# A change to a kernel

A Trainium2 kernel in raw Bass. Each change is traced through the code before it is run; then its result is given, and at the end why.

## The kernel

This version passes the check below. Parts that the changes do not touch are left out, as marked.

~~~python
import concourse.bass as bass
from concourse import mybir
from contextlib import ExitStack
F32 = mybir.dt.float32
F32R = mybir.dt.float32r
ALU = mybir.AluOpType
ACT = mybir.ActivationFunctionType
AX = mybir.AxisListType
P = 128
D = 512
KT = D // P
HEADS = 16
HD = D // HEADS
# ... lines 14 to 16 left out
HALF = 512
# ... lines 18 to 25 left out
NU = len(UNITS)
# ... lines 27 to 39 left out
FIRST_PART = {qt: i for i, parts in enumerate(SLOTS) for qt, k0, _, _ in parts if qt >= 4 and k0 == 0}
# ... lines 41 to 43 left out
NORM_ROWS = {(6, 1): 0, (6, 4): 1, (6, 7): 2, (7, 1): 3, (7, 4): 4, (7, 7): 5, (8, 2): 6, (8, 6): 7}
OUT_TILES = {5: {2: 0, 6: 1}, 6: {2: 2, 6: 3}, 7: {2: 4, 6: 5}, 8: {2: 6, 6: 7}}
ROWS = {(9, 4): (0, 0), (9, 8): (0, 1), (10, 4): (0, 2), (10, 8): (0, 3), (11, 2): (1, 0), (11, 4): (1, 1), (11, 8): (1, 2), (12, 4): (1, 3)}
# ... lines 47 to 59 stand in the diff
FOLD_RING = 4
BLOCK_IN, STAT_LEFT, NORM_LEFT, CROSS_LEFT, CAST_LEFT = 7, 6, 5, 2, 1
TURNS, HADS = [(4, 6), (3, 2), (3, 4), (3, 6)], [(1, 1), (1, 3), (1, 5), (1, 7)]
# ... lines 63 to 68 left out
def side_work(H, heads):
# ... lines 70 to 80 left out
        for place, key in enumerate([("max", 1, i) for i in range(NS)] + [("max", 2, i) for i in range(NS)]):
# ... lines 82 to 88 left out
    if H - n + HEADS < heads:
# ... lines 90 to 92 left out
        if n == KV_STEP:
            units[2].insert(0, ("kv", b + 1, 0))
            units[5].insert(0, ("kv", b + 1, 1))
            units[8].append(("v", b + 1))
    for kind in ("across", "along"):
        for i, (_, at, u) in enumerate(f for f in FOLDS if f[0] == kind):
            if at == left:
                ends[u].append((kind, i))
    for kind, where in (("turn", TURNS), ("had", HADS)):
        for k, (at, u) in enumerate(where):
            if at == left:
# ... lines 104 to 112 stand in the diff
    for H in range(B * HEADS):
        begin, units, ends = side_work(H, B * HEADS)
        order += begin + [key for u in range(NU) for key in units[u] + ends[u]]
    return {key: place for place, key in enumerate(order)}
class Chain:
    def __init__(self, engine, sem):
        self.engine, self.sem, self.base, self.n = engine, sem, 0, 0
    def link(self, instruction):
        self.n += 1
        instruction.then_inc(self.sem, 1)
        self.engine.wait_ge(self.sem, self.base + self.n)
def program(nc, io, B, S):
    TT = S // P
    assert S == 2 * HALF and TT == 8 and B > 1
    x1_dram = nc.dram_tensor("x1_dram", (B, TT, P, D), F32).ap()
    gains_dram = nc.dram_tensor("gains_dram", (2, B, D), F32).ap()
    inverse_dram = nc.dram_tensor("inverse_sums_dram", (4, S), F32).ap()
    qw_dram = nc.dram_tensor("qw_split_dram", (GROUPS, P, 2, KT, P), F32).ap()
# ... lines 131 to 134 left out
    with ctx:
        def sem(name):
            return ctx.enter_context(nc.semaphore(name))
        def place(stack, name, shape, dt=F32):
            return stack.enter_context(nc.sbuf_tensor(name, shape, dt))
        banks = ctx.enter_context(nc.psum_tensor("banks", [P, 8, HALF], F32))
        K = dict(
            ident=place(ctx, "ident", [P, P]), had=place(ctx, "hadamard", [P, P], F32R),
            mod=place(ctx, "mod", [P, 4, KT, B]), eps=place(ctx, "eps", [P, 1]), scratch=place(ctx, "scratch", [P, 1]),
            su=place(ctx, "signs", [P, KT + FT]), sug=place(ctx, "scale_upgate", [P, 2, FT]),
        )
        with ExitStack() as s:
            A = dict(
                ht=place(s, "h_t_split", [P, 2, KT, S], F32R), x=place(s, "x", [P, TT, D]),
                kvw=place(s, "kvw_split", [P, 2, KT, P], F32R), kv=place(s, "kv", [P, S]),
# ... lines 150 to 154 left out
                x1xr=place(s, "x1_and_residual", [P, 4, D]), ga=place(s, "gain_row", [P, D]),
# ... lines 156 to 158 left out
                sums=place(s, "sums", [P, 2, S // HD]), st6=place(s, "ln_stats", [P, TT, 6]), mv=place(s, "ln_mean_var", [P, TT, 2]),
                rs=place(s, "ln_rstd", [P, 3, TT]),
# ... lines 161 to 169 left out
        with ExitStack() as s:
            place(s, "under_q_split", [P, 2 * KT * S + TT * D + 2 * KT * P + S + 2 * S + 2 * KT * P + 2 * HALF + HALF])
            Z = dict(q_split=place(s, "q_weights_split", [P, 2, KT, D], F32R))
# ... lines 173 to 193 left out
def layer_norm_statistics(nc, dve, chain, T, b, t):
    dve.wait_ge(T["x_in"][t], 16 * (b + 1))
    tiles = len(T["x_in"])
    last = nc.vector.bn_stats(T["st6"][:, t, :], T["x"][:, t, :])
    if t == tiles - 1:
        chain.link(last)
        for n in range(tiles):
            last = nc.vector.bn_aggr(T["mv"][:, n, :], T["st6"][:, n, :])
        last.then_inc(T["stats_ready"], 1)
def layer_norm_deviations(nc, act, T, eps, b):
    act.wait_ge(T["stats_ready"], b + 1)
    nc.scalar.activation(T["rs"][:, 0, :], T["mv"][:, :, 1], ACT.Sqrt, bias=eps[:]).then_inc(T["sd_ready"], 1)
def layer_norm_inverses(nc, dve, chain, T, b):
    rs = T["rs"]
    dve.wait_ge(T["sd_ready"], b + 1)
    chain.link(nc.vector.reciprocal(rs[:, 1, :], rs[:, 0, :]))
    nc.vector.scalar_tensor_tensor(out=rs[:, 2, :], in0=T["mv"][:, :, 0], scalar=-1.0, in1=rs[:, 1, :],
                                   op0=ALU.mult, op1=ALU.mult).then_inc(T["rs_ready"], 1)
def layer_norm_rows(nc, act, T, b, t, done="xn_ready"):
    act.wait_ge(T["rs_ready"], b + 1)
    nc.scalar.activation(T["x"][:, t, :], T["x"][:, t, :], ACT.Identity, bias=T["rs"][:, 2, t:t + 1],
                         scale=T["rs"][:, 1, t:t + 1]).then_inc(T[done], 1)
def phase(nc, io, dram, B, S, sem, banks, K, A, W, Z, F):
    TT = S // P
    ALL = B * HEADS
    BLOCKS = B * S // HALF
    STEPS = BLOCKS * FT
    x1_dram, gains_dram, inverse_dram, qw_dram = dram["x1"], dram["gains"], dram["inverse"], dram["qw"]
# ... lines 222 to 228 stand in the diff
    ht, pr, qw, qb, qs, qst, kv, m1, nm, mr = (A[n] for n in ("ht", "pr", "qw", "qb", "qs", "qst", "kv", "m1", "nm", "mr"))
    oraw, sums, og4, ot, x1xr, masked_scores = (A[n] for n in ("oraw", "sums", "og4", "ot", "x1xr", "masked_scores"))
    x, x_in, xn_ready = T["x"], T["x_in"], T["xn_ready"]
    og, on = og4[:, 0:3, :], og4[:, 3, :]
    x1, xr = x1xr[:, 0:2, :], x1xr[:, 2:4, :]
# ... lines 234 to 236 left out
    up_bank, gate_bank, acc = banks[:, 0:2, :], banks[:, 2:4, :], banks[:, 4:8, :]
    def lent(buffer, first, k, n):
        return buffer[:, first:first + k * n].rearrange("p (k n) -> p k n", k=k)
# ... lines 240 to 258 stand in the diff
    ht_lo, kst_ready = sem("ht_lo"), sem("kst_ready")
    qw_in, q_hi = sem("qw_in"), sem("q_hi")
    q_loaded = [sem(f"q_loaded{n}") for n in range(4)]
    m_loaded = [sem(f"m_loaded{n}") for n in range(4)]
    side_full, side_free = ([sem(f"{name}{n}") for n in range(SLOTS_SIDE)] for name in ("side_full", "side_free"))
    nm_ready, scored, exped, masked = sem("nm_ready"), sem("scored"), sem("exped"), sem("masked")
    sums_inverted, inverse_out, inverse_in = sem("sums_inverted"), sem("inverse_out"), sem("inverse_in")
    pv_done, o_copied = sem("pv_done"), [sem("o_copied0"), sem("o_copied1")]
    gathered, group_taken = [sem("gathered0"), sem("gathered1")], sem("group_taken")
    group_scaled, group_hi, group_normed = sem("group_scaled"), sem("group_hi"), sem("group_normed")
    dve_step = sem("dve_step")
    small_in, had_ready = sem("ffn_small_in"), sem("had_ready")
    across_in, raw_in, again_in = sem("across_in"), [sem(f"raw_in{n}") for n in range(FOLD_RING)], [sem(f"again_in{n}") for n in range(FOLD_RING)]
    fold_hi, fold_out = sem("fold_hi"), [sem(f"fold_out{n}") for n in range(2)]
    fx1_in, stats2_ready, sd2_ready, xn2_ready = sem("x1_in"), sem("stats2_ready"), sem("sd2_ready"), sem("xn2_ready")
    turned, h2_ready, crossed, hb_hi, hb_lo = sem("turned"), sem("h2_ready"), sem("crossed"), sem("hb_hi"), sem("hb_lo")
    had_done, ht2_hi, ht2_lo = sem("had_done"), sem("ht2_hi"), sem("ht2_lo")
    ug_in, d_in = [sem(f"ug_in{n}") for n in range(UG_RING)], [sem(f"d_in{n}") for n in range(D_RING)]
    ug_cast, ug_ready, ug_done, silu_ready = sem("ug_cast"), sem("ug_ready"), sem("ug_done"), sem("silu_ready")
# ... lines 278 to 293 left out
    with nc.Block() as block:
        @block.sync
        def _(sp):
# ... lines 297 to 309 left out
            def gather(H):
# ... lines 311 to 318 left out
                for half in range(2):
                    sp.dma_start(og[j * HD:(j + 1) * HD, 2 * half, :], oraw[2 * half * HD:(2 * half + 1) * HD, H % 2, :]).then_inc(gathered[H % 2], 16)
            def spread_inverses(G):
                sp.wait_ge(sums_inverted, G + 1)
                sp.dma_start(inverse_dram.rearrange("j (t q) -> (j t) q", q=S // HD), sums[:, 0, :]).then_inc(inverse_out, 16)
# ... lines 324 to 328 left out
            def load_residual(b, t):
                if b * TT + t >= 2:
                    sp.wait_ge(x1_ready, b * TT + t - 1)
                sp.dma_start(xr[:, t % 2, :], io["x"][b, t]).then_inc(xr_in[t % 2], 16)
            def load_gains(b):
# ... lines 334 to 340 stand in the diff
                sp.dma_start(x1_dram[b, t], x1[:, t % 2, :]).then_inc(x1_out[t % 2], 16)
                if t + 2 < TT:
                    load_residual(b, t + 2)
            def load_rows(b, t):
                for k in range(KT):
                    side_taken(sp, ("rows", b - 1, 1, k))
                sp.dma_start(x[:, t, :], io["x"][b, t]).then_inc(x_in[t], 16)
            def load_block(blk):
# ... lines 349 to 351 left out
                if h == 0:
                    for n in range(2):
                        sp.wait_ge(x1_out[n], 16 * (b + 1) * TT // 2)
# ... lines 355 to 372 left out
            def network(g):
# ... lines 374 to 385 left out
                if g == FT - 1:
                    sp.wait_ge(x1_ready, B * TT)
                    sp.dma_start(gbw[:], gains_dram[1:2].to_broadcast([P, B, D])).then_inc(gbw_in, 16)
            def step(H):
# ... lines 390 to 400 left out
                    fetch_group(begin[0][1] + 1)
                if ALL - H == BLOCK_IN:
# ... lines 403 to 411 stand in the diff
                    load_residual(b - 1, 1)
                if b:
                    for t in OUT_TILES.get(n, {}).values():
                        store_tile(b - 1, t)
                if b == 0 and n < TT // 2 and B > 1:
                    for t in (2 * n, 2 * n + 1):
                        load_rows(1, t)
                if n >= KV_STEP and b + 2 < B:
                    for t in range(3 * (n - KV_STEP), min(TT, 3 * (n - KV_STEP) + 3)):
# ... lines 421 to 424 left out
                if left == AHEAD + 1:
                    for i in range(NS - SLOTS_SIDE, NS):
                        side_taken(sp, ("max", ALL - 1, i))
# ... lines 428 to 439 stand in the diff
                    sp.dma_start(kv_raw[:, :, r * HD:(r + 1) * HD], io["kwT"].rearrange("(k p) n -> p k n", p=P)).then_inc(kvw_in, 16)
                sp.dma_start(kv_raw[:, :, 96:P], io["vwT"].rearrange("(k p) n -> p k n", p=P)).then_inc(kvw_in, 16)
                sp.dma_start(qb[:], io["qb"][0]).then_inc(qw_in, 16)
                load_part(2)
                for r in range(3):
# ... lines 445 to 464 stand in the diff
                sp.wait_ge(qw_out, 16 * GROUPS)
                fetch_group(1)
# ... lines 467 to 488 left out
        def _(act):
            def modulate(key):
# ... lines 491 to 494 left out
                if i >= 2:
                    act.wait_ge(ht_lo, b * 2 * KT + i - 1)
                r = side_filled(act, key)
                nc.scalar.activation(kv[:, i % 2 * HALF:(i % 2 + 1) * HALF], side[:, r, :], ACT.Identity,
                                     bias=mod[:, 0, k, b:b + 1], scale=mod[:, 1, k, b:b + 1]).then_inc(side_free[r], 1)
            def keys_values(key):
# ... lines 501 to 506 stand in the diff
                r = side_filled(act, key)
                nc.scalar.activation(vs[:, key[1] % 2, :, 0:HD], side[:, r, 0:TT * HD].rearrange("p (t d) -> p t d", t=TT),
                                     ACT.Copy).then_inc(side_free[r], 1)
            def queries(key):
# ... lines 511 to 514 left out
                nc.scalar.activation(qs[:, 0, h * HALF:(h + 1) * HALF], side[:, r, :], ACT.Identity, bias=qb[:]).then_inc(q_hi, 1)
            def max_rows(key):
                r = side_filled(act, key)
                nc.scalar.activation(mr[:, key[1] % 2, :], side[0:16, r, 0:P], ACT.Copy).then_inc(side_free[r], 1)
            def load_fold(kind, i):
                if kind == "across":
                    if i == 0:
                        act.wait_ge(kst_ready, 2 * B)
                        act.dma_start(across[:], io["across"]).then_inc(across_in, 16)
                    act.dma_start(raw[:, i % FOLD_RING, :], io["w_down"].rearrange("(q j) n -> j q n", j=FT)[i]).then_inc(raw_in[i % FOLD_RING], 16)
# ... lines 525 to 556 left out
            def turn(nb, k, bank):
                b = nb // 2
                ins = nc.scalar.activation(hs[:, k, :], bank, ACT.Identity, bias=mod[:, 2, k, b:b + 1], scale=mod[:, 3, k, b:b + 1])
# ... lines 560 to 562 left out
            def deviations(nb):
# ... lines 564 to 599 left out
            def side_step(keys):
                for key in keys:
                    if key[0] == "rows":
                        modulate(key)
                    elif key[0] in ("across", "along"):
                        fold_halves(key)
                    elif key[0] == "turn":
                        r = side_filled(act, key)
                        turn(0, key[1], side[:, r, :]).then_inc(side_free[r], 1)
                    elif key[0] == "had":
                        if key[1] == 0:
                            for n in range(2):
                                act.wait_ge(fold_out[n], 16 * FT)
                        r = side_filled(act, key)
                        round_had(0, key[1], side[:, r, :])
                    elif key[0] == "kv":
                        keys_values(key)
                    elif key[0] == "v":
                        values(key)
                    elif key[0] == "q":
                        queries(key)
                    elif key[0] == "top":
                        max_rows(key)
            def evacuate(H, c):
# ... lines 624 to 626 left out
                nc.scalar.activation(oraw[:, H % 2, c * HALF:(c + 1) * HALF], obank[:, c, :], ACT.Copy).then_inc(o_copied[c], 1)
            def round_group(G, half):
                act.wait_ge(group_scaled, 2 * G + half + 1)
                at = slice(half * HALF, (half + 1) * HALF)
                nc.scalar.activation(ot[:, 0, G % GROUPS, at], on[:, at], ACT.Copy).then_inc(group_hi, 1)
            def step(H):
                b, n = divmod(H, HEADS)
                begin, units, ends = side_work(H, ALL)
                if n == ROOT_STEP and b + 1 < B:
                    layer_norm_deviations(nc, act, T, eps, b + 1)
                    nc.scalar.activation(scratch[:], eps[:], ACT.Exp)
# ... lines 638 to 640 left out
                side_step(begin)
                for u in range(NU):
                    at = H * NU + u
                    act.wait_ge(scored, at + 1)
# ... lines 645 to 652 stand in the diff
                    if u == PART_ENDS[1]:
                        evacuate(H, 0)
                    side_step(units[u])
                    if b + 1 < B:
                        if (n, u) in NORM_ROWS:
                            layer_norm_rows(nc, act, T, b + 1, NORM_ROWS[n, u])
# ... lines 659 to 662 left out
                    if (left, u) == (NORM_LEFT, 0):
                        deviations(0)
                    if left == CROSS_LEFT and u == 6:
# ... lines 666 to 696 stand in the diff
            evacuate(ALL - 1, 1)
            for g in range(STEPS):
                network(g)
        @block.gpsimd
        def _(pool):
            nc.gpsimd.memset(ident[:], 0.0).then_inc(const_step, 1)
# ... lines 703 to 705 left out
            pool.wait_ge(const_step, 4)
            nc.gpsimd.affine_select(out=ident[:], in_=ident[:], compare_op=ALU.not_equal, fill=1.0, base=0,
# ... lines 708 to 713 stand in the diff
                    for at in TRIANGLES[u]:
                        triangle = pr[:, u, at:at + P]
# ... lines 716 to 719 left out
        def _(dve):
            chain = Chain(dve, dve_step)
# ... lines 722 to 746 left out
            def split_queries(key):
                _, G, h = key
                dve.wait_ge(q_hi, 2 * G + h + 1)
                r, at = slot(key)[0], slice(h * HALF, (h + 1) * HALF)
                nc.vector.scalar_tensor_tensor(out=qs[:, 1, at], in0=side[:, r, :], scalar=qb[:], in1=qs[:, 0, at].bitcast(F32),
                                               op0=ALU.add, op1=ALU.subtract).then_inc(side_free[r], 1)
            def split_rows(key):
                _, b, h, k = key
                i, at = h * KT + k, slice(h * HALF, (h + 1) * HALF)
# ... lines 756 to 759 left out
            def stack_keys(b, h):
                at = slice(h * HALF, (h + 1) * HALF)
# ... lines 762 to 769 left out
            def add_halves(G, half):
                at = slice(half * HALF, (half + 1) * HALF)
# ... lines 772 to 775 left out
            def scale_group(G, half):
                at = slice(half * HALF, (half + 1) * HALF)
# ... lines 778 to 781 left out
            def split_group(G, half):
                at = slice(half * HALF, (half + 1) * HALF)
# ... lines 784 to 819 left out
                nc.vector.tensor_scalar(xn[:, t, :], fx1[nb % 2][:, t, :], F["mv"][:, t, 0:1], F["rs"][:, 1, t:t + 1],
                                        ALU.subtract, ALU.mult).then_inc(xn2_ready, 1)
# ... lines 822 to 835 left out
            def crossed_rest(nb, ks):
                dve.wait_ge(hb_hi, nb * KT + ks[-1] + 1)
                at = slice(ks[0], ks[-1] + 1)
# ... lines 839 to 918 left out
            def side_step(keys):
                for key in keys:
                    if key[0] == "rows":
                        split_rows(key)
                    elif key[0] == "q":
                        split_queries(key)
                    elif key[0] == "out":
                        project_tile(key)
                    elif key[0] == "along":
                        fold_rest(key)
                    elif key[0] == "shifts":
                        shifts(key)
                    elif key[0] == "had":
                        had_rest(0, key[1], side[:, slot(key)[0], :]).then_inc(side_free[slot(key)[0]], 1)
                    elif key[0] == "max":
                        reduce_slot(key)
                        if key[2] == NS - 1:
                            negate_maxima(key[1])
# ... lines 937 to 990 left out
            def split(hi, lo, raw):
                chain.link(nc.vector.tensor_copy(hi, raw))
                return nc.vector.tensor_tensor(lo, raw, hi.bitcast(F32), ALU.subtract)
            def shifts(key):
                r = side_filled(dve, key)
                for n in range(2):
                    last = nc.vector.scalar_tensor_tensor(out=mod[:, 2 + n], in0=side[:, r, n * KT * B:(n + 1) * KT * B].rearrange("p (k b) -> p k b", k=KT),
                                                          scalar=float(n), in1=su[:, 0:KT].unsqueeze(2).to_broadcast([P, KT, B]),
# ... lines 999 to 1037 stand in the diff
                chain.link(nc.vector.tensor_copy(ow[:, 0, k, :], ow_raw[:, k, :]))
                nc.vector.tensor_tensor(ow[:, 1, k, :], ow_raw[:, k, :], ow[:, 0, k, :].bitcast(F32), ALU.subtract)
            def projection_bias():
# ... lines 1041 to 1043 left out
                chain.link(nc.vector.tensor_copy(ob[2 * HD:2 * HD + 1, :], ob_raw[2 * HD:2 * HD + 1, :]))
                chain.link(nc.vector.tensor_tensor(ob[2 * HD:2 * HD + 1, :], ob_raw[2 * HD:2 * HD + 1, :],
                                                   ob[2 * HD:2 * HD + 1, :].bitcast(F32), ALU.subtract))
            def prepare(H, u):
                if (H, u) == (0, NU - 1):
                    dve.wait_ge(small_in, 80)
# ... lines 1050 to 1073 stand in the diff
                network(g)
            outputs(BLOCKS - 1)
        @block.tensor
        def _(pe):
# ... lines 1078 to 1082 left out
            def product(out, weights, moving, kts, last=True):
                for k in range(kts):
                    for a, m in ((0, 0), (0, 1), (1, 0)):
                        ins = nc.tensor.matmul(out, weights(a, k), moving(m, k), start=(k == 0 and a + m == 0),
                                               stop=(last and k == kts - 1 and a == 1))
                return ins
            def rows(key):
                _, b, h, k = key
# ... lines 1091 to 1106 stand in the diff
                product(side[:, r, :], lambda p, k: kvw[:, p, k, :],
                        lambda p, k: ht[:, p, k, h * HALF:(h + 1) * HALF], KT).then_inc(side_full[r], 1)
            def values(key):
                b = key[1]
                for h in range(2):
                    side_taken(pe, ("kv", b, h))
                r = side_slot(key)
                for t in range(TT):
                    last = nc.tensor.transpose(side[:, r, t * HD:(t + 1) * HD], kv[96:P, t * P:(t + 1) * P], ident[96:P, 96:P])
                last.then_inc(side_full[r], 1)
            def queries(key):
                _, G, h = key
                pe.wait_ge(qw_in, 32 * G + 16)
                if G == 0:
                    pe.wait_ge(q0_ready, 1)
                if G % GROUPS == 0:
                    pe.wait_ge(ht_lo, G // GROUPS * 2 * KT + (h + 1) * KT)
# ... lines 1124 to 1228 left out
            def side_step(keys):
                for key in keys:
                    if key[0] == "rows":
                        rows(key)
                    elif key[0] == "kv":
                        keys_values(key)
                    elif key[0] == "v":
                        values(key)
                    elif key[0] == "q":
                        queries(key)
                    elif key[0] == "max":
                        max_slot(key)
                    elif key[0] == "top":
                        max_top(key)
                    elif key[0] in ("across", "along"):
# ... lines 1244 to 1250 stand in the diff
                    elif key[0] == "had":
                        pe.wait_ge(hb_lo, key[1] + 1)
                        r = side_slot(key)
                        had_tile(0, key[1], side[:, r, :]).then_inc(side_full[r], 1)
                    else:
                        output(key)
            def score(H, u):
# ... lines 1258 to 1264 stand in the diff
                    pe.wait_ge(exped, at - SLOTS_SCORE + 1)
                for kt, q0, w, col in UNITS[u]:
                    last = nc.tensor.matmul(score_bank[:, at % SLOTS_SCORE, col:col + w], kst[0:98, b % 2, kt * P:(kt + 1) * P],
                                            qst[0:98, s, q0:q0 + w], start=True, stop=True)
                last.then_inc(scored, 1)
            def weigh(H, part):
                b = H // HEADS
                if part == 0:
                    pe.wait_ge(masked, H * len(TRIANGLES) + 3)
                    pe.wait_ge(exped, H * NU + PART_ENDS[0] + 1)
                    if H % HEADS == 0:
                        side_taken(pe, ("v", b))
                    for c in range(2):
# ... lines 1278 to 1284 stand in the diff
                for i, (half, u, kt, q0, w, col) in enumerate(WEIGHED[part]):
                    c = q0 // HALF
                    ends = c == part and (half, c) not in [(p[0], p[3] // HALF) for p in WEIGHED[part][i + 1:]]
                    last = nc.tensor.matmul(obank[half * 2 * HD:(half + 1) * 2 * HD, c, q0 - c * HALF:q0 - c * HALF + w],
# ... lines 1289 to 1329 stand in the diff
                    if u == (PART_ENDS[1] if H else FIRST_WEIGHED):
                        weigh(H, 0)
            weigh(ALL - 1, 1)
# ... lines 1333 to 1342 left out
def kernel(**inputs):
# ... lines 1344 to 1348 left out
    B, S, _ = x.shape
# ... lines 1350 to 1353 left out
    arrays = dict(
        x=lay(x.reshape(B, S // P, P, D)),
        cT=lay(a["c"].T.reshape(KT, P, B).transpose(1, 0, 2)),
        wmod=lay(a["wmod"]),
# ... lines 1358 to 1367 left out
    io = {k: nc.dram_tensor(f"in_{k}", v.shape, mybir.dt.from_np(v.dtype), kind="ExternalInput").ap() for k, v in arrays.items()}
    io["out"] = nc.dram_tensor("out", (B, S // P, P, D), F32, kind="ExternalOutput").ap()
# ... lines 1370 to 1372 left out
~~~

## The check

Each version is built for the chip and then run in the instruction-level simulator with its race detector on. The run must end, and the outputs must be finite and agree with the reference within bounds. A version can fail by a data race, a semaphore race, a deadlock, NaN or inf, wrong values, a read of memory that it has not written, or a refusal by the build. The simulator fills memory that was never written with NaN and refuses most reads of bytes that still belong to an earlier tile.

## Change 1, to the kernel above

~~~diff
--- before.py
+++ after.py
@@ -47,13 +47,13 @@
 KV_STEP = 13
 TOP_UNIT, FIRST_WEIGHED = 2, 6
 STACK_UNITS = (3, 7)
-PARTS = (0, 1, 2, 5, 3, 4)
-PART_BANK = {0: 0, 1: 1, 2: 2, 5: 0, 3: 6, 4: 7}
-BESIDE_MAXIMA = {("max", 0, 2 * k + 1): (5, k) for k in range(KT)}
-PART_BEHIND = {("kv", 0, 1): 2, ("top", 0): 3}
+FIRST_PARTS, LATER_PARTS = (0, 1), (2, 5, 3, 4)
+PART_ROWS = 32
+PART_BANKS = (6, 7)
+BESIDE_MAXIMA = {("max", 0, 2 * k + 1): k for k in range(KT)}
 FIRST_TOP_UNIT = 6
 SHIFTS_STEP, SHIFTS_UNIT = 1, 4
-FLOOR_STEPS, FLOORS = (2, 3), 5
+FLOOR_STEP, FLOORS = 2, 5
 PROJECTION_STEPS = (1, 5)
 FOLDS = [("across", left, u) for left, us in ((18, (4, 8)), (17, (4, 8)), (16, (4, 8)), (15, (2, 4, 6, 8)), (14, (4, 8)), (13, (4, 8)), (12, (4, 8))) for u in us]
 FOLDS += [("along", left, u) for left, us in ((10, (4, 8)), (9, (4, 8)), (8, (4, 8)), (7, (2, 4, 6, 8)), (6, (4, 8)), (5, (4, 8)), (4, (4, 8))) for u in us]
@@ -104,9 +104,8 @@
                 ends[u].append((kind, k))
     return begin, units, ends
 def side_before():
-    order = [("rows", 0, h, k) for h in range(2) for k in range(KT)]
-    order.insert(2 * KT - 1, ("q", 0, 0))
-    order += [("q", 0, 1), ("kv", 0, 0), ("kv", 0, 1)]
+    order = [("rows", 0, 0, k) for k in range(KT)] + [("rows", 0, 1, 0), ("rows", 0, 1, 1), ("q", 0, 0)]
+    order += [("rows", 0, 1, 2), ("rows", 0, 1, 3), ("kv", 0, 0), ("q", 0, 1), ("kv", 0, 1)]
     return order + [("max", 0, i) for i in range(NS)] + [("top", 0), ("v", 0)]
 def side_places(B):
     order = side_before()
@@ -222,7 +221,7 @@
     across_rows, down_rows = dram["across"], dram["down"]
     ident, had, mod, eps, scratch, su, sug = (K[n] for n in ("ident", "had", "mod", "eps", "scratch", "su", "sug"))
     T = dict(x=A["x"], st6=A["st6"], mv=A["mv"], rs=A["rs"], x_in=[sem(f"x_in{t}") for t in range(TT)],
-             stats_ready=sem("stats_ready"), sd_ready=sem("sd_ready"), rs_ready=sem("rs_ready"), xn_ready=sem("xn_ready"), first_xn=sem("first_xn"), first_last_xn=sem("first_last_xn"))
+             stats_ready=sem("stats_ready"), sd_ready=sem("sd_ready"), rs_ready=sem("rs_ready"), xn_ready=sem("xn_ready"), first_xn=sem("first_xn"))
     SLOTS_SCORE, SLOTS_SIDE = 3, 3
     score_bank, side, obank = banks[:, 0:3, :], banks[:, 3:6, :], banks[:, 6:8, :]
     ow, kvw, mask, kvb, ob, ones, kst, vs, ga = (A[n] for n in ("ow", "kvw", "mask", "kvb", "ob", "ones", "kst", "vs", "ga"))
@@ -240,19 +239,20 @@
     og_flat = og4[:].rearrange("p a s -> p (a s)")
     q_raw, q_split, ow_raw = x1xr[:], Z["q_split"], Z["ow_raw"]
     kv_raw = lent(masked_scores[:].rearrange("p a n -> p (a n)"), 0, KT, P)
-    wm = {0: lent(og_flat, 0, KT, D), 1: lent(og_flat, KT * D, KT, D), 2: Z["wm2"][:], 5: Z["wm5"][:],
-          3: lent(og_flat, 0, KT, D), 4: lent(og_flat, KT * D, KT, D)}
-    parts = {m: oraw[0:B, at, n * D:(n + 1) * D] for m, at, n in ((0, 0, 0), (1, 0, 1), (3, 1, 0), (4, 1, 1))}
-    parts.update({2: Z["gain_parts"][0:B, 0, :], 5: Z["gain_parts"][0:B, 1, :]})
-    gains, signs, sizes, wsd = Z["gains"][0:B], x1xr[0:B, 0, :], x1xr[0:B, 1, :], x1xr[0:B, 2, :]
+    wm_first = og_flat.rearrange("p (m k n) -> p m k n", m=2, k=KT)
+    wm = {0: wm_first[:, 0], 1: wm_first[:, 1], 2: Z["wm2"][:], 5: Z["wm5"][:], 3: wm_first[:, 0], 4: wm_first[:, 1]}
+    part_rows = (oraw[:, 0, 0:D], Z["gain_parts"][:, 0, :])
+    both = slice(0, PART_ROWS + B)
+    gains, signs, sizes, wsd = Z["gains"][both, 0, :], x1xr[both, 0, :], x1xr[both, 1, :], x1xr[PART_ROWS:PART_ROWS + B, 2, :]
     ob_raw, had_raw = ga[0:2 * HD + 1, :], x1xr[:, 3, 0:P]
-    ct, cs = lent(sums[:, 0, :], 0, KT, B), lent(sums[:, 1, :], 0, KT, B)
+    ct, cs = lent(sums[:, 0, :], 0, KT, B), lent(ga[:], 0, KT, PART_ROWS)
     shift_banks = banks[:, 7, 0:2 * KT * B].rearrange("p (m k b) -> p m k b", m=2, k=KT)
-    c_in, wm_in = sem("c_in"), {m: sem(f"wmod_in{m}") for m in range(6)}
+    c_in, wm_in, wm_first_in = sem("c_in"), {m: sem(f"wmod_in{m}") for m in LATER_PARTS}, [sem(f"wmod_first_in{k}") for k in range(KT)]
+    cs_clear, first_stats, first_sd, first_rs, first_pool_xn = sem("cs_clear"), sem("first_stats"), sem("first_sd"), sem("first_rs"), sem("first_pool_xn")
     kvw_in, qw_raw_in, ow_in, kvb_in, ob_in = sem("kvw_in"), sem("qw_raw_in"), sem("ow_in"), sem("kvb_in"), sem("ob_in")
     const_step, const_ready = sem("const_step"), sem("const_ready")
     silu_done, part_done, part_copied, gains_ready = sem("silu_c_done"), sem("part_done"), sem("part_copied"), sem("gains_ready")
-    shifts_done, mod_ready, kvw_hi, q0_hi = sem("shifts_done"), sem("mod_ready"), sem("kvw_hi"), sem("q0_hi")
+    shifts_done, mod_ready, kvw_hi, q0_hi, qw_hi, part_turned = sem("shifts_done"), sem("mod_ready"), sem("kvw_hi"), sem("q0_hi"), sem("qw_hi"), sem("part_turned")
     gains_out, kvw_ready, q0_ready, qw_split_ready, qw_out = sem("gains_out"), sem("kvw_ready"), sem("q0_ready"), sem("qw_split_ready"), sem("qw_out")
     x1_ready, xr_in, ga_in = sem("x1_ready"), [sem("xr_in0"), sem("xr_in1")], sem("ga_in")
     x1_out = [sem(f"x1_out{n}") for n in range(2)]
@@ -334,7 +334,7 @@
                 if b:
                     sp.wait_ge(x1_ready, b * TT)
                 else:
-                    sp.wait_ge(gains_out, 16)
+                    sp.wait_ge(gains_out, 32)
                 sp.dma_start(ga[:], gains_dram[0, b:b + 1].to_broadcast([P, D])).then_inc(ga_in, 16)
             def store_tile(b, t):
                 sp.wait_ge(x1_ready, b * TT + t + 1)
@@ -403,9 +403,10 @@
                     load_block(0)
                 if H:
                     gather(H - 1)
-                if H == FLOOR_STEPS[1] + 1:
+                if H == FLOOR_STEP + 1:
                     sp.wait_ge(gains_ready, 1)
-                    sp.dma_start(gains_dram.rearrange("g b n -> b g n"), gains).then_inc(gains_out, 16)
+                    for n in range(2):
+                        sp.dma_start(gains_dram[n], gains[n * PART_ROWS:n * PART_ROWS + B]).then_inc(gains_out, 16)
                 if b and n == 2:
                     load_gains(b - 1)
                     load_residual(b - 1, 0)
@@ -428,12 +429,15 @@
                     load_upgate(1)
             def begin():
                 wmv = io["wmod"].rearrange("(k p) (m n) -> m p k n", p=P, n=D)
+                wmk = io["wmod"].rearrange("(k p) (m n) -> k p m n", p=P, n=D)
                 def load_part(m):
                     sp.dma_start(wm[m], wmv[m]).then_inc(wm_in[m], 16)
                 sp.dma_start(ct, io["cT"]).then_inc(c_in, 16)
-                for m in (0, 1):
-                    load_part(m)
-                for t in range(TT):
+                for t in range(TT // 2):
+                    sp.dma_start(x[:, t, :], io["x"][0, t]).then_inc(x_in[t], 16)
+                for k in range(KT):
+                    sp.dma_start(wm_first[:, :, k, :], wmk[k, :, 0:len(FIRST_PARTS), :]).then_inc(wm_first_in[k], 16)
+                for t in range(TT // 2, TT):
                     sp.dma_start(x[:, t, :], io["x"][0, t]).then_inc(x_in[t], 16)
                 sp.dma_start(q_raw, io["qwT"].rearrange("(k p) n -> p k n", p=P)).then_inc(qw_raw_in, 16)
                 for r in range(3):
@@ -445,20 +449,21 @@
                     sp.dma_start(kvb[r * HD:(r + 1) * HD, :], io["kb"]).then_inc(kvb_in, 16)
                 sp.dma_start(kvb[96:P, :], io["vb"]).then_inc(kvb_in, 16)
                 load_part(5)
-                sp.wait_ge(part_done, 2)
+                sp.wait_ge(part_done, 1)
                 load_part(3)
+                load_part(4)
                 for h in range(2):
                     side_taken(sp, ("q", 0, h))
                 for H in range(3):
                     load_stack(H)
-                load_part(4)
-                sp.wait_ge(qw_split_ready, 1)
+                sp.wait_ge(qw_split_ready, KT)
                 for G in range(GROUPS):
                     sp.dma_start(qw_dram[G], q_split[:, :, :, G * P:(G + 1) * P].bitcast(F32)).then_inc(qw_out, 16)
                 load_max(0)
                 for to, of in ((had_raw, io["had"]), (su[:, 0:KT], io["su_ug"]), (su[:, KT:], io["su_dp"]), (sug[:], io["ws_ug"]),
                                (wsd, io["ws_dp"].to_broadcast([B, D]))):
                     sp.dma_start(to, of).then_inc(small_in, 16)
+                sp.wait_ge(part_done, 2)
                 for row in (0, 2 * HD):
                     sp.dma_start(ga[row:row + 1, :], io["ob"]).then_inc(ob_in, 16)
                 sp.dma_start(ow_raw[:], io["owT"].rearrange("(k p) n -> p k n", p=P)).then_inc(ow_in, 16)
@@ -501,6 +506,7 @@
                 h = key[2]
                 if h == 0 and key[1] == 0:
                     act.wait_ge(kvb_in, 64)
+                act.wait_ge(ht_lo, key[1] * 2 * KT + 2 * KT - 1 + h)
                 r = side_filled(act, key)
                 nc.scalar.activation(kv[:, h * HALF:(h + 1) * HALF], side[:, r, :], ACT.Identity, bias=kvb[:]).then_inc(side_free[r], 1)
             def values(key):
@@ -645,8 +651,6 @@
                     if H:
                         act.wait_ge(pv_done, (H - 1) * PARTS_OF_HEAD + (1 if u <= PART_ENDS[0] else 2))
                     nc.scalar.activation(pr[:, u, :], score_bank[:, at % SLOTS_SCORE, :], ACT.Exp, scale=SCALE).then_inc(exped, 1)
-                    if (H, u) == (0, KT):
-                        copy_part(4)
                     side_step(ends[u])
                     if u == PART_ENDS[0] and H:
                         evacuate(H - 1, 1)
@@ -666,31 +670,33 @@
                         round_crossed(0, range(KT))
                     if (left, u) == (CAST_LEFT, 5):
                         cast_upgate(0)
-            def copy_part(m):
-                act.wait_ge(part_done, PARTS.index(m) + 1)
-                nc.scalar.activation(parts[m], banks[0:B, PART_BANK[m], :], ACT.Copy).then_inc(part_copied, 1)
+            def copy_parts(n, rows):
+                act.wait_ge(part_done, n + 1)
+                nc.scalar.activation(part_rows[n][0:rows], banks[0:rows, PART_BANKS[n], :], ACT.Copy).then_inc(part_copied, 1)
+            def first_deviations(h, stats, done):
+                act.wait_ge(stats, 1)
+                at = slice(h * TT // 2, (h + 1) * TT // 2)
+                nc.scalar.activation(T["rs"][:, 0, at], T["mv"][:, at, 1], ACT.Sqrt, bias=eps[:]).then_inc(done, 1)
             act.wait_ge(c_in, 16)
-            nc.scalar.activation(cs, ct, ACT.Silu).then_inc(silu_done, 1)
-            copy_part(0)
-            layer_norm_deviations(nc, act, T, eps, 0)
-            copy_part(1)
-            for t in (TT - 2, TT - 1):
-                layer_norm_rows(nc, act, T, 0, t, "first_last_xn")
+            act.wait_ge(cs_clear, 1)
+            nc.scalar.activation(cs[:, :, 0:B], ct, ACT.Silu).then_inc(silu_done, 1)
+            first_deviations(0, first_stats, first_sd)
+            copy_parts(0, len(FIRST_PARTS) * PART_ROWS)
             act.wait_ge(mod_ready, 1)
             for key in side_before():
-                if key == ("top", 0):
-                    copy_part(5)
                 side_step([key])
-                if key == ("rows", 0, 0, 1):
+                if key == ("rows", 0, 0, 0):
+                    first_deviations(1, T["stats_ready"], T["sd_ready"])
+                if key == ("rows", 0, 0, 3):
                     act.wait_ge(qw_raw_in, 16)
                     nc.scalar.activation(qw[:, 0], q_raw[:, :, 0:P], ACT.Copy).then_inc(q0_hi, 1)
-                if key == ("rows", 0, 0, 3):
                     act.wait_ge(kvw_in, 64)
                     nc.scalar.activation(kvw[:, 0], kv_raw, ACT.Copy).then_inc(kvw_hi, 1)
                     nc.scalar.activation(scratch[:], eps[:], ACT.Exp)
                 if key == ("kv", 0, 1):
-                    copy_part(2)
-            copy_part(3)
+                    nc.scalar.activation(q_split[:, 0], q_raw, ACT.Copy).then_inc(qw_hi, 1)
+                if key == ("top", 0):
+                    copy_parts(1, len(LATER_PARTS) * PART_ROWS)
             act.wait_ge(qw_out, 16 * GROUPS)
             for H in range(ALL):
                 step(H)
@@ -708,6 +714,20 @@
                                     pattern=[[-1, P]], channel_multiplier=1).then_inc(const_ready, 1)
             nc.gpsimd.affine_select(out=mask[:, HALF - P:HALF], in_=mask[:, HALF - P:HALF], compare_op=ALU.is_ge, fill=-BIG,
                                     base=0, pattern=[[-1, P]], channel_multiplier=1).then_inc(const_ready, 1)
+            def first_rows(h, inverted):
+                pool.wait_ge(inverted, 1)
+                for t in (h * TT // 2 + 2, h * TT // 2 + 3):
+                    nc.gpsimd.tensor_scalar(x[:, t, :], x[:, t, :], T["mv"][:, t, 0:1], T["rs"][:, 1, t:t + 1],
+                                            ALU.subtract, ALU.mult).then_inc(first_pool_xn, 1)
+            first_rows(0, first_rs)
+            first_rows(1, T["rs_ready"])
+            pool.wait_ge(q0_hi, 1)
+            nc.gpsimd.tensor_tensor(qw[:, 1], q_raw[:, :, 0:P], qw[:, 0].bitcast(F32), ALU.subtract).then_inc(q0_ready, 1)
+            pool.wait_ge(kvw_hi, 1)
+            nc.gpsimd.tensor_tensor(kvw[:, 1], kv_raw, kvw[:, 0].bitcast(F32), ALU.subtract).then_inc(kvw_ready, 1)
+            pool.wait_ge(qw_hi, 1)
+            for k in range(KT):
+                nc.gpsimd.tensor_tensor(q_split[:, 1, k, :], q_raw[:, k, :], q_split[:, 0, k, :].bitcast(F32), ALU.subtract).then_inc(qw_split_ready, 1)
             for H in range(ALL):
                 for u in TRIANGLES:
                     pool.wait_ge(exped, H * NU + u + 1)
@@ -999,39 +1019,56 @@
                                                           op0=ALU.add, op1=ALU.mult)
                 last.then_inc(side_free[r], 1)
             def early():
+                nc.vector.memset(cs, 0.0).then_inc(cs_clear, 1)
                 nc.vector.memset(eps[:], EPS)
                 nc.vector.memset(obank[2 * HD:4 * HD, 0, 0:P], 0.0)
                 nc.vector.memset(kst[96:98, :, :].bitcast(F32), 1.0)
                 chain.link(nc.vector.memset(ones[:].bitcast(F32), 0.0))
                 for row in (0, 2 * HD):
                     nc.vector.memset(ones[row:row + 1, :].bitcast(F32), 1.0)
-                for t in range(TT):
-                    layer_norm_statistics(nc, dve, chain, T, 0, t)
-                layer_norm_inverses(nc, dve, chain, T, 0)
-                dve.wait_ge(T["rs_ready"], 1)
-                for t in range(TT - 2):
-                    if t == TT // 2:
-                        dve.wait_ge(shifts_done, 1)
-                        for n in range(2):
-                            last = nc.vector.tensor_scalar(mod[:, n], shift_banks[:, n], float(n), None, ALU.add)
-                        last.then_inc(mod_ready, 1)
+                first_statistics(0, range(TT // 2))
+                first_aggregates(0, first_stats)
+                first_inverses(0, first_sd, first_rs)
+                first_statistics(1, range(TT // 2, TT - 1))
+                dve.wait_ge(shifts_done, 1)
+                for n in range(2):
+                    last = nc.vector.tensor_scalar(mod[:, n], shift_banks[:, n], float(n), None, ALU.add)
+                last.then_inc(mod_ready, 1)
+                first_statistics(1, [TT - 1])
+                first_aggregates(1, T["stats_ready"])
+            def first_statistics(h, tiles):
+                for t in tiles:
+                    dve.wait_ge(x_in[t], 16)
+                    last = nc.vector.bn_stats(T["st6"][:, t, :], x[:, t, :])
+                if t % (TT // 2) == TT // 2 - 1:
+                    chain.link(last)
+            def first_aggregates(h, done):
+                for t in range(h * TT // 2, (h + 1) * TT // 2):
+                    last = nc.vector.bn_aggr(T["mv"][:, t, :], T["st6"][:, t, :])
+                last.then_inc(done, 1)
+            def first_inverses(h, deviations, done):
+                at = slice(h * TT // 2, (h + 1) * TT // 2)
+                dve.wait_ge(deviations, 1)
+                nc.vector.reciprocal(T["rs"][:, 1, at], T["rs"][:, 0, at]).then_inc(done, 1)
+                dve.wait_ge(done, 1)
+                for t in (h * TT // 2, h * TT // 2 + 1):
                     nc.vector.tensor_scalar(x[:, t, :], x[:, t, :], T["mv"][:, t, 0:1], T["rs"][:, 1, t:t + 1],
                                             ALU.subtract, ALU.mult).then_inc(T["first_xn"], 1)
-            def floor(n, stage):
-                g, out = Z["gain_parts"][0:B, n, :], gains[:, n, :]
-                if (n, stage) == (0, 0):
-                    dve.wait_ge(part_copied, PARTS.index(5) + 1)
+            def floor(stage):
+                g = part_rows[1][both]
+                if stage == 0:
+                    dve.wait_ge(part_copied, 2)
                     dve.wait_ge(small_in, 80)
-                if stage == 0:
                     chain.link(nc.vector.tensor_scalar(signs, g, 0.0, 2.0, ALU.is_ge, ALU.mult))
                 elif stage == 1:
                     chain.link(nc.vector.tensor_scalar(signs, signs, 1.0, None, ALU.subtract))
                 elif stage == 2:
                     chain.link(nc.vector.scalar_tensor_tensor(out=sizes, in0=g, scalar=-1.0, in1=g, op0=ALU.mult, op1=ALU.max))
                 elif stage == 3:
-                    chain.link(nc.vector.scalar_tensor_tensor(out=out, in0=sizes, scalar=0.25, in1=signs, op0=ALU.max, op1=ALU.mult))
-                elif n == 1:
-                    nc.vector.tensor_tensor(out, out, wsd, ALU.mult).then_inc(gains_ready, 1)
+                    chain.link(nc.vector.scalar_tensor_tensor(out=gains, in0=sizes, scalar=0.25, in1=signs, op0=ALU.max, op1=ALU.mult))
+                else:
+                    last_rows = gains[PART_ROWS:PART_ROWS + B]
+                    nc.vector.tensor_tensor(last_rows, last_rows, wsd, ALU.mult).then_inc(gains_ready, 1)
             def projection_weights(k):
                 if k == 0:
                     dve.wait_ge(ow_in, 16)
@@ -1050,24 +1087,16 @@
                     nc.vector.tensor_scalar(su[:, KT:], su[:, KT:], float(FF) ** -0.5, None, ALU.mult)
                     chain.link(nc.vector.tensor_scalar(su[:, 0:KT], su[:, 0:KT], float(D) ** -0.5, None, ALU.mult))
                     nc.vector.tensor_copy(had[:], had_raw).then_inc(had_ready, 1)
-                if H in FLOOR_STEPS and u < FLOORS:
-                    floor(FLOOR_STEPS.index(H), u)
+                if H == FLOOR_STEP and u < FLOORS:
+                    floor(u)
             early()
             before = side_before()
             for key in before:
+                side_step([key])
+                if key == ("rows", 0, 0, 0):
+                    first_inverses(1, T["sd_ready"], T["rs_ready"])
                 if key[0] == "kv":
                     stack_keys(key[1], key[2])
-                side_step([key])
-                if key == ("rows", 0, 0, 2):
-                    dve.wait_ge(q0_hi, 1)
-                    nc.vector.tensor_tensor(qw[:, 1], q_raw[:, :, 0:P], qw[:, 0].bitcast(F32), ALU.subtract).then_inc(q0_ready, 1)
-                if key == ("q", 0, 0):
-                    dve.wait_ge(kvw_hi, 1)
-                    nc.vector.tensor_tensor(kvw[:, 1], kv_raw, kvw[:, 0].bitcast(F32), ALU.subtract).then_inc(kvw_ready, 1)
-                if key == ("rows", 0, 1, KT - 1):
-                    chain.link(nc.vector.tensor_copy(q_split[:, 0], q_raw))
-                if key == ("q", 0, 1):
-                    nc.vector.tensor_tensor(q_split[:, 1], q_raw, q_split[:, 0].bitcast(F32), ALU.subtract).then_inc(qw_split_ready, 1)
             for H in range(ALL):
                 step(H)
             for g in range(STEPS):
@@ -1091,16 +1120,15 @@
                 if b:
                     pe.wait_ge(xn_ready, (b - 1) * TT + (h + 1) * TT // 2)
                 else:
-                    pe.wait_ge(T["first_xn"], TT - 2 if h else TT // 2)
-                    if h:
-                        pe.wait_ge(T["first_last_xn"], 2)
+                    pe.wait_ge(T["first_xn"], (h + 1) * TT // 4)
+                    pe.wait_ge(first_pool_xn, (h + 1) * TT // 4)
                 r = side_slot(key)
                 for t in range(TT // 2):
                     last = nc.tensor.transpose(side[:, r, t * P:(t + 1) * P], x[:, h * TT // 2 + t, k * P:(k + 1) * P], ident[:])
                 last.then_inc(side_full[r], 1)
             def keys_values(key):
                 _, b, h = key
-                pe.wait_ge(ht_lo, (b + 1) * 2 * KT)
+                pe.wait_ge(ht_lo, b * 2 * KT + (h + 1) * KT)
                 if b == 0:
                     pe.wait_ge(kvw_ready, 1)
                 r = side_slot(key)
@@ -1244,7 +1272,7 @@
                         fold_tile(key)
                     elif key[0] == "shifts":
                         r = side_slot(key)
-                        turned_parts((3, 4), side[:, r, :]).then_inc(side_full[r], 1)
+                        turned_parts(1, 2, side[:, r, :]).then_inc(side_full[r], 1)
                     elif key[0] == "turn":
                         r = side_slot(key)
                         turn(0, key[1], side[:, r, :]).then_inc(side_full[r], 1)
@@ -1258,7 +1286,7 @@
                 b, s = H // HEADS, H % 4
                 at = H * NU + u
                 if at == 0:
-                    pe.wait_ge(part_copied, PARTS.index(5) + 1)
+                    pe.wait_ge(part_copied, 2)
                 if u == 0:
                     pe.wait_ge(m_loaded[s], 16 * (H // 4 + 1))
                 if at >= SLOTS_SCORE:
@@ -1278,7 +1306,7 @@
                         if H:
                             pe.wait_ge(o_copied[c], H)
                         else:
-                            pe.wait_ge(part_copied, PARTS.index(3) + c + 1)
+                            pe.wait_ge(part_copied, c + 1)
                 else:
                     pe.wait_ge(masked, (H + 1) * len(TRIANGLES))
                 begun = {(half, 1) for half in range(2)} if part else set()
@@ -1289,41 +1317,45 @@
                                             vs[:, b % 2, kt, :], pr[:, u, col:col + w], start=(half, c) not in begun, stop=ends)
                     begun.add((half, c))
                 last.then_inc(pv_done, 1)
-            def part_product(m, k):
-                if k == 0:
-                    pe.wait_ge(wm_in[m], 16)
-                    if m == 5:
-                        pe.wait_ge(part_copied, 1)
-                ins = nc.tensor.matmul(banks[0:B, PART_BANK[m], :], cs[:, k, :], wm[m][:, k, :], start=(k == 0), stop=(k == KT - 1))
+            def part_products(n, ms, k):
+                for i, m in enumerate(ms):
+                    at = slice(i * PART_ROWS, (i + 1) * PART_ROWS)
+                    ins = nc.tensor.matmul(banks[at, PART_BANKS[n], :], cs[:, k, :], wm[m][:, k, :], start=(k == 0), stop=(k == KT - 1))
                 if k == KT - 1:
                     ins.then_inc(part_done, 1)
-            def turned_parts(ms, out):
-                for n, m in enumerate(ms):
-                    pe.wait_ge(part_copied, PARTS.index(m) + 1)
+            def turned_parts(n, first, out):
+                pe.wait_ge(part_copied, n + 1)
+                for i in range(2):
+                    at = slice((first + i) * PART_ROWS, (first + i) * PART_ROWS + B)
                     for k in range(KT):
-                        last = nc.tensor.transpose(out[:, (n * KT + k) * B:(n * KT + k + 1) * B], parts[m][:, k * P:(k + 1) * P], ident[0:B, 0:B])
+                        last = nc.tensor.transpose(out[:, (i * KT + k) * B:(i * KT + k + 1) * B], part_rows[n][at, k * P:(k + 1) * P], ident[at, at])
+                    if i == 0:
+                        last.then_inc(part_turned, 1)
+                        pe.wait_ge(part_turned, n + 1)
                 return last
             pe.wait_ge(silu_done, 1)
-            for m in (0, 1):
-                for k in range(KT):
-                    part_product(m, k)
+            for k in range(KT):
+                pe.wait_ge(wm_first_in[k], 16)
+                part_products(0, FIRST_PARTS, k)
             pe.wait_ge(const_ready, 2)
-            turned_parts((0, 1), banks[:, 7, :]).then_inc(shifts_done, 1)
-            for key in side_before():
+            before = side_before()
+            side_step(before[:1])
+            turned_parts(0, 0, banks[:, PART_BANKS[1], :]).then_inc(shifts_done, 1)
+            for key in before[1:]:
                 side_step([key])
                 if key in BESIDE_MAXIMA:
-                    part_product(*BESIDE_MAXIMA[key])
-                if key in PART_BEHIND:
-                    for k in range(KT):
-                        part_product(PART_BEHIND[key], k)
+                    k = BESIDE_MAXIMA[key]
+                    if k == 0:
+                        pe.wait_ge(mod_ready, 1)
+                        for m in LATER_PARTS:
+                            pe.wait_ge(wm_in[m], 16)
+                    part_products(1, LATER_PARTS, k)
             for H in range(ALL):
                 begin, units, ends = side_work(H, ALL)
                 side_step(begin)
                 for u in range(NU):
                     score(H, u)
                     side_step(units[u])
-                    if H == 0 and u < KT:
-                        part_product(4, u)
                     side_step(ends[u])
                     if u == PART_ENDS[0] and H:
                         weigh(H - 1, 1)
~~~

### Trace

1. Hunks in order.
- Constants: parts become FIRST_PARTS (0,1) and LATER_PARTS (2,5,3,4), in 32-row groups of banks 6 and 7; one floor step.
- `side_before`: q(0,0) after rows(0,1,1); kv(0,0) before q(0,1).
- Names: `first_last_xn` is gone. `wm_first`, `part_rows` and `both` are new; `cs` moves to `ga` as [P,4,32]; new semaphores.
- SP: `gains_out` 32; two gains DMAs; x tiles 0..3 before the weights; part_done waits 1 and 2; qw_split_ready KT.
- ACT: an extra `ht_lo` wait, `copy_parts`, `first_deviations`, and `q_split` hi.
- Pool: normalises tiles 2,3,6,7 and forms the low halves of qw, kvw and q_split.
- DVE: halved statistics, `floor` on both gains at once, subtractions removed.
- PE: new row waits, `part_products`, `turned_parts`, weigh waits.

2. Start chain. DVE memsets `cs` and increments cs_clear. ACT waits 1 on it, then writes `cs[:, :, 0:B]` and increments silu_done, on which PE waits. Columns B..31 are therefore zero, not NaN, and all 32 rows of each product are written. `ct` has KT*B columns inside the 32 of `sums`, so B<=8 fits under 32.

3. First products. For k=0..3, PE waits `wm_first_in[k]` 16 and writes bank 6 rows 0:32 and 32:64. Does the second start=True clear the first group's bits? The Trainium skill's PSUM page puts the zero region at bank x 32-partition quadrant, and these are quadrants 0 and 1, so the groups stay apart. DVE's `memset(obank[2 * HD:4 * HD, 0, 0:P])` also hits bank 6 and is not ordered with these matmuls, because cs_clear fires earlier. It touches quadrants 2 and 3 only; the same page measures different quadrants of one bank as clean. Nothing later puts a part in rows 64:128 of bank 6, so the zeros survive until weigh.

4. First half of the norm. DVE runs bn_stats for t=0..3; 3%4==3 links the chain; the aggregates increment first_stats. ACT takes Sqrt over 0:4 and increments first_sd. DVE's reciprocal increments first_rs, DVE waits on it, then normalises tiles 0,1 (first_xn=2). Pool waits first_rs and does 2,3 (first_pool_xn=2). `mv` reaches Pool through first_stats, first_sd, first_rs. PE rows(0,0,0) needs 2 and 2: met.

5. Is there a cycle around mod_ready? PE does rows(0,0,0), then turned_parts(0), which needs part_copied 1. ACT does first_deviations(0), then copy_parts(0), which needs part_done 1, already given. DVE runs statistics 4..6 and waits shifts_done; PE gives it, and DVE writes mod and mod_ready. ACT modulates rows(0,0,0), then waits stats_ready; DVE has only tile 7 and the aggregates before that increment. DVE then does split_rows for that key, waits sd_ready, and inverts. Tiles 4..7 bring both counts to 4, as rows(0,1,*) requires. No cycle. In range(4,7) the last t is 6, which links nothing; t=7 alone links, before the aggregates. For b=1 the waits on stats, sd and rs are 2, and b=0 gave one each.

6. turned_parts(0): operands at partitions 0 and 32 are different row tiles writing bank 7. The i=0 batch's last transpose increments part_turned, and `pe.wait_ge(part_turned, n + 1)` waits 1. The later call, n=1, reads rows 64 and 96 and waits 2. `ident[at, at]` is a B x B diagonal block, so it is an identity. This closes the row-tile collision.

7. Pool's low halves. ACT gives q0_hi and kvw_hi after rows(0,0,3), while Pool finishes first_rows(1), which needs rs_ready only. PE q(0,0) comes after rows(0,1,1) and waits q0_ready; DVE needs nothing from q before inverting. kv_raw lies in masked_scores: a later max reduction follows PE's kv step, and that waits kvw_ready, so Pool's read is finished. `q_split[:, 0]` comes from ACT after kv(0,1), qw_hi orders Pool's four subtractions, and SP waits 4 before copying out and before loading over x1xr. No Pool operand is in PSUM.

8. The `kv` staging buffer. PE kv(0,0) now waits ht_lo 4 only. Could ACT overwrite a half still being split? Half 0 holds i=0,2,4,6, and ACT waits 8-1+0=7, so i=6 is done. Half 1 holds i=7, and the wait is 8. For b=1 the waits are 15 and 16. The added ACT line covers exactly the relaxed wait. PE reads ht half 0 at 4 and half 1 at 8, as produced.

9. SP order. part_done 1 guards loading 3 and 4 over wm_first. Both load before the side_taken waits. PE stops at max 1 for mod_ready and wm_in of 2,5,3,4, and SP's issue of those loads needs only part_done 1. SP's load_max(0) waits on qw_out, from Pool's split, from ACT after kv(0,1), which PE has already passed. SP's part_done 2 comes after load_max, so the maxima can finish. Only then does ob_raw overwrite `ga`, where `cs` was. gather(0) into og follows on SP, after part_done 2.

10. Later products. k=0..3 ride on max 1,3,5,7 and write four quadrants of bank 7. mod_ready precedes k=0, so DVE's read of shift_banks is over. The four groups have separate zero regions, and the maxima's printed consumer works from `side`. After top, ACT copies 128 rows. weigh waits part_copied 1 for bank 6 and 2 for bank 7, matching PART_BANKS.

11. Floor. Rows 0:B hold part 2 and 32:32+B part 5; the rows between are zero and give 0.25, finite. wsd sits at 32:32+B, beside `last_rows`. Stages 0..3 are chained and stage 4 gives gains_ready. SP at H=3 stores rows 0 and 32 to gains_dram[0] and [1]: 32 counts, matching load_gains. shifts takes quadrants 2 and 3, parts 3 and 4, in the old order.
   The shapes of Z["gains"] and Z["gain_parts"] are in lines left out; their old [0:B] slices show more rows than B were meant.

12. Overlays. oraw[:,0] holds parts 0 and 1, read before shifts_done; evacuate(0) comes far later. x1xr is reloaded after Pool's reads. mv and rs for b=1 are rewritten after Pool's b=0 reads, through first_pool_xn, PE and side_full. Semaphores grow by about eight; the full total cannot be formed.

13. Weighing. No fault follows from the printed lines. The riskiest access is bank 7: two row tiles, then four column groups over DVE's shift data. It is closed by `pe.wait_ge(part_turned, n + 1)` and `pe.wait_ge(mod_ready, 1)`. The kv reuse is closed by ACT's new ht_lo wait. What remains is unseen shapes and the builder's view of Pool writing F32R. The forecast is a pass.

Verdict before the run: it passes the check (chance of passing: 80 in 100).

### Result

The version deadlocked.

~~~text
DeadlockException: Deadlock detected!
simulate(): machine quiescent with 22 timeline(s) still parked — deadlock:
  core 0 I-11714: parked on SemWait { wait: SyncWait { sync_type: semaphore, id: 170, ant_name: Some("side_free0"), wait_mode: sem_ge_imm, wait_value: Some(28), wait_reg: None }, receive_overhead_ns: 29 }
  core 0 I-211: parked on SemWait { wait: SyncWait { sync_type: semaphore, id: 177, ant_name: Some("sums_inverted"), wait_mode: sem_ge_imm, wait_value: Some(1), wait_reg: None }, receive_overhead_ns: 0 }
  core 0 I-2143: parked on SemWait { wait: SyncWait { sync_type: semaphore, id: 180, ant_name: Some("pv_done"), wait_mode: sem_ge_imm, wait_value: Some(9), wait_reg: None }, receive_overhead_ns: 4 }
  core 0 I-5554: parked on SemWait { wait: SyncWait { sync_type: semaphore, id: 175, ant_name: Some("exped"), wait_mode: sem_ge_imm, wait_value: Some(46), wait_reg: None }, receive_overhead_ns: 35 }
[cut]
~~~

## Trying a fix

The printed part of the message has SP at `sums_inverted` 1, so at the start of step 5, after `gather(3)`, and a wait for `side_free0` 28, likely PE's; `pv_done` 9 and `exped` 46 also fit heads 4 and 5. The DVE line is cut. Change 1 put `for n in range(2)` into SP's `step(H)`, where `b, n = divmod(H, HEADS)` still serves the later lines. At H=3 the loop leaves n=1, so `for t in (2 * n, 2 * n + 1)` loads tiles 2 and 3 again, not 6 and 7. `x_in[6]` and `x_in[7]` stay at 16, while `layer_norm_statistics` for b=1 waits for 32. DVE likely parks there, before it inverts the sums, and the other engines follow. The repair must keep `n`; renaming the added loop's variable does so and keeps both stores. No other printed added loop overwrites a step index.

~~~diff
--- before.py
+++ after.py
@@ -406,6 +406,6 @@
                 if H == FLOOR_STEP + 1:
                     sp.wait_ge(gains_ready, 1)
-                    for n in range(2):
-                        sp.dma_start(gains_dram[n], gains[n * PART_ROWS:n * PART_ROWS + B]).then_inc(gains_out, 16)
+                    for part in range(2):
+                        sp.dma_start(gains_dram[part], gains[part * PART_ROWS:part * PART_ROWS + B]).then_inc(gains_out, 16)
                 if b and n == 2:
                     load_gains(b - 1)
~~~

With `n` still 3 after the gains stores, step 3 loads tiles 6 and 7 of batch 1, their `x_in` counts reach 32, and tiles 2 and 3 are no longer loaded twice. No count, space or order is added, and `gains_out` still reaches 32. The remaining risk is a fault that the deadlock hid: the later reuse of `kv` under the relaxed `ht_lo` wait, the gains rows, or a race in the startup overlays. The traced waits there hold, so a pass is likely. Chance of passing: 84 in 100.

The patched version passed the check.

The run confirms that keeping `n` lets the program end with outputs inside the bounds; it does not show where DVE was parked, and the patched version was not run on a chip. The patch cures the fault, adds no wait and gives up no part of the change. The try placed SP "at the start of step 5, after `gather(3)`" and quoted SP's `b, n = divmod(H, HEADS)`; both rest on left-out lines and are likely, not shown.

## Why change 1 failed

The rule is Python's scoping: a `for` loop rebinds its variable in the enclosing function, and the value stays after the loop. It comes from the code, not from the chip. Before the change, the gains were stored by one `dma_start` with no loop, so `n` kept its value to the end of the step. A chip would be harmed too: the Trainium skill's page on debugging hangs names unsatisfiable semaphore waits as a cause of hangs.

The trace in hindsight. Step 11 went wrong. It followed the new store at H=3 and counted "32 counts, matching load_gains", but treated the loop as if it had no effect beyond its two DMAs. It did not ask what `n` meant in that function. The next printed lines use it, among them `if b and n == 2:`, `OUT_TILES.get(n, {})` and `if b == 0 and n < TT // 2 and B > 1:`. Reading H=3 to the end of the step would have shown the tiles of H=1 loaded again.

Step 9 says that `load_max(0)` waits on `qw_out`, which no printed line shows: the body of `load_max` is left out. The last printed wait before the call is `sp.wait_ge(qw_split_ready, KT)`, and the `qw_out` transfers are issued between the two. The deadlock does not turn on this. Step 13's claim that no fault follows from the printed lines was therefore false, because of the slip in step 11.

To carry over. When a change adds a loop inside a function that builds instructions, check whether its variable is already in use there, and run the rest of that step with the value the loop leaves behind, recounting every per-tile semaphore.
